# A change to a kernel

A Trainium2 kernel in raw Bass. Each change is traced through the code before it is run; then its result is given, and at the end why.

## The inputs

From the reference program:

~~~python
kernel_name = 'mk_xattn_ffn_d2_seqx_r4_63d3e3'
~~~

The reference program's inputs, by name, type and shape:

~~~text
x: float32 [4, 512, 256]
ctx_1024: float32 [4, 512, 256]
mask_Bx1xSxS2_ik0: int32 [4, 1, 512, 512]
L0_xattn_W_Q: float32 [256, 256]
L0_xattn_W_K: float32 [256, 256]
L0_xattn_W_V: float32 [256, 256]
L0_xattn_W_O: float32 [256, 256]
L0_ffn_ln1_g: float32 [256]
L0_ffn_ln1_b: float32 [256]
L0_ffn_ln2_g: float32 [256]
L0_ffn_ln2_b: float32 [256]
L0_ffn_wq: float32 [256, 256]
L0_ffn_bq: float32 [256]
L0_ffn_wk: float32 [256, 256]
L0_ffn_bk: float32 [256]
L0_ffn_wv: float32 [256, 256]
L0_ffn_bv: float32 [256]
L0_ffn_wo: float32 [256, 256]
L0_ffn_bo: float32 [256]
L0_ffn_gate_w: float32 [256, 8]
L0_ffn_gate_b: float32 [8]
L0_ffn_w1: float32 [8, 256, 1024]
L0_ffn_b1: float32 [8, 1024]
L0_ffn_w2: float32 [8, 1024, 256]
L0_ffn_b2: float32 [8, 256]
L1_xattn_Wq: float32 [256, 256]
L1_xattn_bq: float32 [256]
L1_xattn_Wk: float32 [256, 256]
L1_xattn_bk: float32 [256]
L1_xattn_Wv: float32 [256, 256]
L1_xattn_bv: float32 [256]
L1_xattn_Wo: float32 [256, 256]
L1_xattn_bo: float32 [256]
L1_ffn_Wg: float32 [256, 256]
L1_ffn_bg: float32 [256]
L1_ffn_We: float32 [8, 256, 256]
L1_ffn_be: float32 [8, 256]
~~~

## The kernel

This version passes the check below. Parts that the changes do not touch are left out, as marked.

~~~python
from contextlib import ExitStack
import numpy as np
import concourse.bass as bass
from concourse import mybir
F32 = mybir.dt.float32
BF16 = mybir.dt.bfloat16
I32 = mybir.dt.int32
U32 = mybir.dt.uint32
ALU = mybir.AluOpType
ACT = mybir.ActivationFunctionType
AX = mybir.AxisListType
P = 128
B, S, D, H = 4, 512, 256, 16
# ... lines 14 to 17 left out
NG = H // HG
# ... lines 19 to 33 left out
class Signal:
    def __init__(self, sem, per, lead=0):
        self.sem, self.per, self.lead = sem, per, lead
    def at(self, i, k=0):
        return i * self.per + (self.lead + k)
# ... lines 39 to 41 left out
class Memory:
    def __init__(self, nc, ctx):
        def sb(name, shape, dt=F32):
            return ctx.enter_context(nc.sbuf_tensor(name, shape, dt))
# ... lines 46 to 106 left out
        self.ps = ctx.enter_context(nc.psum_tensor("ps", [P, 8, 512], F32))
# ... lines 108 to 110 left out
        at = [0]
# ... lines 112 to 121 left out
            kw = dict(zip(names[1:], shape[1:]))
            return v.rearrange(f"p ({' '.join(names)}) -> p {' '.join(names)}", **kw)
        self.hn = take(self.r1, T * D, [T, D])
        self.hT = take(self.r1, C * S, [C, S])
        self.cin = take(self.r1, T * D, [T, D])
        self.cT = take(self.r1, C * S, [C, S])
        self.parts = [take(self.r1, PARTS * S // 2, [PARTS, S], BF16) for _ in range(2 * C)]
        self.res = [take(self.r1, S, [S]) for _ in range(2)]
        self.junk = [take(self.r1, S // 2, [S], BF16) for _ in range(8)]
        self.mint = take(self.r1, T * S, [T, S], I32)
        self.mbS = take(self.r1, T * S // 2, [T, S], BF16)
        self.mbT = take(self.r1, T * S // 2, [T, S], BF16)
        self.w1 = self.r1[:, :].rearrange("p (c e f) -> p c e f", c=C, e=E)
        at[0] = 0
        self.we = take(self.r1, C * E * D, [C, E, D])
        self.be = take(self.r1, E * D, [E, D])
        at[0] = 0
        self.probs = take(self.r2, T * HG * S, [T, HG, S])
        self.qst = [take(self.r2, HG * S // 2, [HG, S], BF16) for _ in range(NG)]
        self.kst = [take(self.r2, HG * S // 2, [HG, S], BF16) for _ in range(NG)]
        self.v = take(self.r2, B * NG * T * GW, [B, NG, T, GW])
        self.vg = [take(self.r2, T * HG * VW, [T, HG, VW]) for _ in range(2)]
        self.ot = take(self.r2, S, [S])
        self.o = take(self.r2, T * D, [T, D])
        self.oT = take(self.r2, C * S, [C, S])
        at[0] = 0
        self.w2 = take(self.r2, FT * E * D, [FT, E, D])
        self.b2 = take(self.r2, E * D, [E, D])
        gate_from = at[0]
        self.rnT = [take(self.r2, C * S, [C, S]), self.w[0][:, 2:4, :, :].rearrange("p i c d -> p i (c d)")]
        self.rn = take(self.r2, NT * D, [B, T, D])
        logits_from = at[0]
        self.logits = take(self.r2, T * D, [T, D])
        at[0] = gate_from
        self.at_row = take(self.r2, NT * P // 2, [NT, P], BF16)
        at[0] = logits_from
        self.at_slot = take(self.r2, NT * 3 * SLOTS // 2, [NT, 3, SLOTS], BF16)
        at[0] = 0
        self.exps = take(self.r2, T * D, [T, D])
        at[0] = gate_from
        self.xg = [take(self.r2, D, [D]) for _ in range(DEPTH)]
        self.xT = [take(self.r2, C * P, [C, P]) for _ in range(2)]
        self.mid = take(self.r2, F, [F])
        self.midT = take(self.r2, FT * P, [FT, P])
        self.y = [take(self.r2, D, [D]) for _ in range(DEPTH)]
        self.yg = self.r2[:, 0:NT * D].rearrange("p (t d) -> p t d", t=NT)
class Attention:
    def __init__(self, nc, stage, mem, dram, name, w, cross, norms, affine, cols, rows, masked, self_block,
                 fresh, rest, x_first=None):
        self.fresh, self.rest, self.x_first = fresh, rest, x_first
        self.mem, self.dram, self.name = mem, dram, name
        self.w, self.cross, self.norms, self.affine = mem.w[w], cross, norms, affine
        self.cols, self.rows, self.masked, self.self_block = cols, rows, masked, self_block
        self.used = []
        def sig(what, per, lead=0):
            self.used.append(stage.enter_context(nc.semaphore(f"{name}_{what}")))
            return Signal(self.used[-1], per, lead)
        self.passed = {eng: stage.enter_context(nc.semaphore(f"{name}_{eng}_passed")) for eng in ("dve", "pool")}
        self.stat = [sig(f"stat{n}", T) for n in range(norms)]
        self.aggr = [sig(f"aggr{n}", T) for n in range(norms)]
        self.scale = [sig(f"scale{n}", 2) for n in range(norms)]
        if norms == 2:
            self.first_norm = sig("first_norm", T)
        self.hn_ready = sig("hn_ready", T)
        self.hT_ps = sig("hT_ps", C)
        self.hT_ready = sig("hT_ready", C, C)
        if cross:
            self.c_loaded = sig("c_loaded", 16)
            self.cT_ps = sig("cT_ps", C, C)
            self.cT_ready = sig("cT_ready", C, C)
        self.qk_ps = sig("qk_ps", 2 * C, 2 * C)
        self.hi = sig("hi", 2 * C)
        self.r1 = sig("r1", 2 * C)
        self.midp = sig("midp", 2 * C)
        self.lo = sig("lo", 2 * C, 2 * C)
        self.stored = [sig(f"stored{n}", 16 * PARTS, 16 * PARTS) for n in range(2 * C)]
        self.v_ps = sig("v_ps", 2)
        self.v_ready = sig("v_ready", 2, 2)
        if masked:
            self.mask_loaded = sig("mask_loaded", 16)
            self.mbS_ready = sig("mbS_ready", 1)
            self.mbT_ready = sig("mbT_ready", 1)
        if fresh:
            self.preset = sig("preset", 1)
        self.stacks = [sig(f"stacks{s}", 32) for s in range(NG)]
        self.shift = [sig(f"shift{s}", 16) for s in range(NG)]
        self.s_ps = sig("s_ps", UNITS)
        self.s_max = sig("s_max", UNITS)
        self.cut = sig("cut", CUTS)
        self.m_ps = sig("m_ps", 1)
        self.m_sb = sig("m_sb", 1)
        self.st_ps = sig("st_ps", UNITS)
        self.p_exp = sig("p_exp", UNITS)
        self.vg_ready = sig("vg_ready", 1)
        self.pv = sig("pv", T, T)
        self.ot_sb = sig("ot_sb", 1, 1)
        self.ot_ps = sig("ot_ps", 1, 1)
        self.quotient = sig("quotient", QUOTIENT)
        self.oT_ps = sig("oT_ps", C)
        self.oT_sb = sig("oT_sb", C)
        self.op_ps = sig("op_ps", 2)
        self.op_used = sig("op_used", 2)
        if self_block:
            self.step = sig("step", 2 * STEPS)
            self.acc_ready = sig("acc_ready", 2)
            self.acc_stored = sig("acc_stored", 32, 32)
            self.x_done = self.step
        else:
            self.x_done = self.op_used if rows is None else sig("x_done", 2)
def each_batch(eng, body):
    with eng.Fori(0, B - 1) as b:
        body(b, b + 1)
    body(B - 1, None)
QK = 2 * C
def of_query(n):
    return n >= C
def bias_of(a, n):
    at = a.cols["qk"] + (C if not of_query(n) else 0) + n % C
    return a.mem.cols[:, at:at + 1]
def load_stacks(sp, a, b, g):
    for dst, src in ((a.mem.qst[g], a.dram["q"]), (a.mem.kst[g], a.dram["k"])):
        rows = src[b, g * GW:(g + 1) * GW, :, :].rearrange("(h r) t n -> (r t) h n", h=HG)
        sp.dma_start(dst[0:ROWS, :, :], rows).then_inc(a.stacks[g].sem, 16)
EARLY = (0, 1, 6, 7)
EACH = 4
def early_scores(pe, a, i):
    mem = a.mem
    for v in range(EACH * i, EACH * (i + 1)):
        if v == 0:
            pe.wait_ge(a.hT_ready.sem, a.hT_ready.at(B))
            pe.wait_ge(a.stacks[0].sem, 32)
            if a.fresh:
                pe.wait_ge(a.preset.sem, NG + 4)
        if v == 2:
            pe.wait_ge(a.v_ready.sem, a.v_ready.at(B))
        if v >= len(EARLY):
            pe.wait_ge(a.s_max.sem, v - len(EARLY) + 1)
        h, t = v // T, v % T
        pe.matmul(mem.ps[:, EARLY[v % len(EARLY)], :], mem.qst[0][0:ROWS, h, t * P:(t + 1) * P],
                  mem.kst[0][0:ROWS, h, :], start=True, stop=True).then_inc(a.s_ps.sem, 1)
def early_maxima(dve, a, i):
    for v in range(EACH * i, EACH * (i + 1)):
        maximum(dve, a, 0, v, EARLY[v % len(EARLY)])
def maximum(dve, a, G, v, bank):
    mem = a.mem
    h, t = v // T, v % T
    out = mem.m[:, 0, t, h:h + 1]
    if a.masked:
        wait_alone(dve, a.s_ps.sem, a.s_ps.at(G, v + 1), a.passed["dve"])
        ins = dve.tensor_tensor_reduce(mem.junk[bank], mem.ps[:, bank, :], mem.mbS[:, t, :], 1.0, FLOOR,
                                       ALU.add, ALU.max, out)
    else:
        dve.wait_ge(a.s_ps.sem, a.s_ps.at(G, v + 1))
# ... lines 275 to 283 left out
def project_vector(dve, a):
# ... lines 285 to 302 left out
    def statistics(b):
        for t in range(T):
            if a.norms == 2:
                dve.wait_ge(a.first_norm.sem, a.first_norm.at(b, t + 1))
            src = mem.x[:, b, t, :] if a.norms == 1 else mem.hn[:, t, :]
            dve.bn_stats(mem.stats[:, t, :], src).then_inc(a.stat[last].sem, 1)
# ... lines 309 to 311 left out
    def normalise(b):
# ... lines 313 to 315 left out
        for t in range(T):
            src = mem.x[:, b, t, :] if a.norms == 1 else mem.hn[:, t, :]
            dve.tensor_scalar(mem.hn[:, t, :], src, mem.mv[:, t, 0:1], mem.rstd[:, t:t + 1],
# ... lines 319 to 367 left out
    early = B - 1
    def start():
        dve.sem_inc(a.v_ready.sem, a.v_ready.lead)
        dve.sem_inc(a.lo.sem, a.lo.lead)
        if a.x_first is not None:
            dve.wait_ge(*a.x_first)
        if a.norms == 2:
            for b in range(early):
                statistics_first(b)
            dve.wait_ge(a.aggr[0].sem, a.aggr[0].at(early))
# ... lines 378 to 381 left out
    def rest_of_batches():
        for sem, value in a.rest:
            dve.wait_ge(sem, value)
        if a.norms == 2:
            dve.wait_ge(a.aggr[1].sem, a.aggr[1].at(1))
            for b in range(early, B):
# ... lines 388 to 391 left out
def project_gpsimd(pool, a):
# ... lines 393 to 414 left out
    if a.fresh:
# ... lines 416 to 479 left out
def project_tensor(pe, a):
# ... lines 481 to 498 left out
    def body(b, ahead):
# ... lines 500 to 512 left out
        for n in range(QK):
# ... lines 514 to 517 left out
            src = mem.hT if of_query(n) else kv
            pe.wait_ge(a.lo.sem, a.lo.at(b - 1, n + 1))
            for c in range(C):
                ins = pe.matmul(ps[:, 2 + n, :], a.w[:, 0 if of_query(n) else 1, c, (n % C) * P:(n % C + 1) * P],
                                src[:, c, :], start=(c == 0), stop=(c == C - 1))
# ... lines 523 to 539 left out
def project_sync(sp, a):
    mem = a.mem
    def context(b):
        if a.cross:
            sp.wait_ge(a.cT_ps.sem, a.cT_ps.at(b))
            sp.dma_start(mem.cin[:, :, :], a.dram["ctx"][b]).then_inc(a.c_loaded.sem, 16)
    def parts(b, n):
# ... lines 547 to 550 left out
        for i, (r0, r1) in enumerate(runs):
            if of_query(n):
                src = mem.parts[n][:, 0:r1 - r0, :]
            else:
                src = mem.parts[n][:, i:i + 1, :].to_broadcast([P, r1 - r0, S])
            sp.dma_start(out[:, r0:r1, :], src).then_inc(a.stored[n].sem, 16)
    def body(b, second):
        for n in range(QK):
            if n == QK - 1 and second is not None:
                context(second)
            parts(b, n)
    def begin():
        for n in range(QK):
            sp.sem_inc(a.stored[n].sem, a.stored[n].lead)
        context(0)
    def rest_of_batches():
        context(1)
        if a.masked:
            load_mask(sp, a, 0)
        with sp.Fori(0, B - 2) as b:
            body(b, b + 2)
        for n in range(QK):
            sp.wait_ge(a.stored[n].sem, a.stored[n].at(1))
        load_stacks(sp, a, 0, 0)
        load_stacks(sp, a, 0, 1)
        body(B - 2, None)
        body(B - 1, None)
    return begin, rest_of_batches
UNITS = T * HG
ROUND = NG * UNITS
LEAD = UNITS + 13
CUTS = 4
QUOTIENT, STEPS = 3, 3
DEEP = 3
ST, SB = 0, DEEP
OB = 2 * DEEP
MISC = OB + 1
NEXT_STAGE = (3, 5)
LAST_TURN, LAST_OUT = (2, 5), (3, 4)
LATE = 2
M_STEP, TURN_STEP = 7, 12
OUT_TURNS = (3, 5)
OUT_TILES = ((2, 2), (2, 3), (3, 2), (3, 3))
def before(b, n):
    n -= DEEP
    if n < 0:
        b = b - 1
        n = max(m for m in range(ROUND) if m % DEEP == (n + DEEP) % DEEP)
    return NG * b + n // UNITS, n % UNITS
def led(G, g, u):
    n = LEAD + u
    more = n // UNITS
# ... lines 603 to 609 stand in the diff
        sp.wait_ge(a.m_sb.sem, a.m_sb.at(G, 1))
        sp.dma_start(mem.qst[g][ROWS:KROWS, :, :], mem.mT[:, :]).then_inc(a.shift[g].sem, 16)
    def body(b, first, last):
        for g in range(NG):
            G = NG * b + g
            ahead = (b, g + 2) if g < 2 else (b + 1, g - 2)
            if not (last and g >= 2):
                if not (first and g < 2):
                    sp.wait_ge(a.st_ps.sem, a.st_ps.at(G - 1))
                load_stacks(sp, a, *ahead)
            if a.self_block and g == OUT_TILES[-1][0] and not first:
                store(b - 1)
            if not (last and g == NG - 1):
                shift(*((b, g + 1) if g < NG - 1 else (b + 1, 0)))
            if a.masked and g == 0 and not last:
                sp.wait_ge(a.mbS_ready.sem, a.mbS_ready.at(b, 1))
                load_mask(sp, a, b + 1)
            if meanwhile is not None:
                meanwhile(sp, b, g)
    def store(b):
        for k in range(2):
            sp.wait_ge(a.acc_ready.sem, a.acc_ready.at(b, k + 1))
            sp.dma_start(a.dram["acc"][b, :, 2 * k:2 * k + 2, :], mem.total_x[:, 2 * k:2 * k + 2, :])\
              .then_inc(a.acc_stored.sem, 16)
    if a.self_block:
        sp.sem_inc(a.acc_stored.sem, a.acc_stored.lead)
    for n in range(2 * C):
        sp.wait_ge(a.stored[n].sem, a.stored[n].at(B))
    shift(0, 0)
    body(0, True, False)
# ... lines 640 to 648 stand in the diff
        G = NG * b + g
        if not (type(b) is int and G < 2):
            wait_alone(pool, a.pv.sem, a.pv.at(G - 1), a.passed["pool"])
        pool.tensor_copy(mem.vg[g % 2][:, :, :, 0:DK],
                         mem.v[:, b, g, :, :].rearrange("p t (h d) -> p t h d", h=HG)).then_inc(a.vg_ready.sem, 1)
    pool.wait_ge(a.v_ready.sem, a.v_ready.at(B))
    for g in range(NG):
        gather(0, g)
    with pool.Fori(1, B) as b:
        for g in range(NG):
            gather(b, g)
def attend_scalar(act, a, meanwhile):
    mem = a.mem
    ps = mem.ps
    def exps(b, g, u):
        G = NG * b + g
        act.wait_ge(a.st_ps.sem, a.st_ps.at(G, u + 1))
        if u % HG == 0:
            act.wait_ge(a.pv.sem, a.pv.at(G - 1, u // HG + 1))
        act.activation(mem.probs[:, u // HG, u % HG, :], ps[:, ST + (UNITS * g + u) % DEEP, :], ACT.Exp,
                       scale=SCALE).then_inc(a.p_exp.sem, 1)
    def out_copy(G):
        act.wait_ge(a.pv.sem, a.pv.at(G, T))
        act.wait_ge(a.ot_ps.sem, a.ot_ps.at(G))
        act.activation(mem.ot, ps[:, OB, :], ACT.Copy).then_inc(a.ot_sb.sem, 1)
    def maxima(G, used=None):
        act.wait_ge(a.m_ps.sem, a.m_ps.at(G, 1))
        if used is not None:
            b, g = used
            act.wait_ge(a.shift[g].sem, a.shift[g].at(b, 16))
        act.activation(mem.mT[:, :], ps[0:PARTS * HG, MISC, 0:S // 2].bitcast(BF16), ACT.Copy)\
           .then_inc(a.m_sb.sem, 1)
    def oT_copy(b, c, bank=MISC):
        act.wait_ge(a.oT_ps.sem, a.oT_ps.at(b, c + 1))
        act.activation(mem.oT[:, c, :], ps[:, bank, :], ACT.Copy).then_inc(a.oT_sb.sem, 1)
    def body(b, first, last):
        for g in range(NG):
            G = NG * b + g
            for u in range(UNITS):
                exps(b, g, u)
                if g == 1 and not first and u in OUT_TURNS:
                    oT_copy(b - 1, OUT_TURNS.index(u))
                if u == LATE and not (first and g == 0):
                    out_copy(G - 1)
                if u == M_STEP and not (last and g == NG - 1):
# ... lines 694 to 701 left out
    meanwhile()
    for c in range(C):
        oT_copy(B - 1, c, LAST_TURN[c])
def attend_tensor(pe, a, meanwhile):
# ... lines 706 to 734 left out
    def products(G, g, kt):
# ... lines 736 to 742 left out
        ins.then_inc(a.pv.sem, 1)
# ... lines 744 to 803 left out
    pe.sem_inc(a.pv.sem, a.pv.lead)
# ... lines 805 to 819 left out
    meanwhile()
# ... lines 821 to 825 left out
def attend_vector(dve, a, meanwhile, beside=None):
# ... lines 827 to 853 left out
    def residual(b, k, bank=MISC):
# ... lines 855 to 858 left out
        if not a.self_block:
# ... lines 860 to 862 left out
            if row is not None:
                dve.wait_ge(a.op_used.sem, a.op_used.at(b, k + 1))
                dve.tensor_tensor(x, x, row, ALU.add).then_inc(a.x_done.sem, 1)
# ... lines 866 to 877 left out
        dve.wait_ge(a.acc_stored.sem, a.acc_stored.at(b))
        dve.tensor_tensor(y, x, u, ALU.add).then_inc(a.acc_ready.sem, 1)
        wait_alone(dve, a.acc_ready.sem, a.acc_ready.at(b, k + 1), a.passed["dve"])
        dve.tensor_copy(x, u).then_inc(a.step.sem, 1)
    def mask_for_scores(b):
        if type(b) is not int or b:
            wait_alone(dve, a.st_ps.sem, a.st_ps.at(NG * b), a.passed["dve"])
        dve.tensor_copy(mem.mbT[:, :, :], mem.mbS[:, :, :]).then_inc(a.mbT_ready.sem, 1)
    def body(b, first, last):
        for g in range(NG):
            G = NG * b + g
            if a.masked and g == 0 and not first:
                mask_for_scores(b)
            for u in range(UNITS):
                unit = led(G, g, u)
                if unit is not None:
                    led_group, s, v = unit
                    if a.masked and (s, v) == (0, 0):
                        mask_for_maxima(dve, a, b + 1)
                    maximum(dve, a, led_group, v, led_bank(UNITS * g + u))
                    if v == UNITS - 1:
                        split(led_group)
                if u == TURN_STEP + 1 and not (first and g == 0):
                    normalise(G - 1, b if g else b - 1, (g - 1) % NG, first)
                if not first and (g, u - 1) in OUT_TILES[1::2]:
                    residual(b - 1, OUT_TILES[1::2].index((g, u - 1)))
                if last and (g, u) == NEXT_STAGE:
                    meanwhile()
    if a.masked:
        mask_for_scores(0)
    split(0)
    for v in range(LEAD - UNITS):
        maximum(dve, a, 1, v, led_bank(UNITS - LEAD + v))
    body(0, True, False)
    with dve.Fori(1, B - 1) as b:
        body(b, False, False)
    body(B - 1, False, True)
    normalise(B * NG - 1, B - 1, NG - 1, False)
    if beside is not None:
        dve.wait_ge(a.oT_ps.sem, a.oT_ps.at(B))
        beside()
    for k in range(2):
        residual(B - 1, k, LAST_OUT[k])
    dve.wait_ge(a.x_done.sem, a.x_done.at(B))
CHOICE = 2 * T + 2
DEPTH = 6
# ... lines 924 to 934 stand in the diff
            return Signal(self.used[-1], per, lead)
        self.passed = {eng: stage.enter_context(nc.semaphore(f"{name}_{eng}_passed")) for eng in ("dve", "pool")}
        self.stat = sig("stat", T)
        self.aggr = sig("aggr", T)
        self.scale = sig("scale", 2)
        self.rn_ready = sig("rn_ready", 1)
        self.rn_stored = sig("rn_stored", 16)
        self.rnT_ps = sig("rnT_ps", C, C)
        self.rnT_ready = sig("rnT_ready", C, C)
        self.g_ps = sig("g_ps", 2)
        self.logit = sig("logit", 2, 2)
        self.choice = sig("choice", CHOICE)
        if hidden is None:
            self.ntop = sig("ntop", 1)
            self.exps = sig("exps", T, T)
        self.route = sig("route", 1)
        self.onehot = sig("onehot", 1)
        self.counts = sig("counts", 1)
        self.placed = sig("placed", 1)
        self.tokens = sig("tokens", 1)
        self.experts = sig("experts", 1)
        self.routed = sig("routed", 1)
        leads = [16 * earlier * len(range(j, SLOTS, DEPTH)) for j in range(DEPTH)]
        self.gathered = [Signal(gathered[j], 16, leads[j]) for j in range(DEPTH)]
        self.stored = [Signal(scattered[j], 16) for j in range(DEPTH)] if hidden is not None else \
            [sig(f"stored{j}", 16) for j in range(DEPTH)]
        self.tx_ps = sig("tx_ps", 1)
        self.xT_ready = sig("xT_ready", 1, 2)
        self.h_ps = sig("h_ps", 2)
        self.mid_ready = sig("mid_ready", 2, 2)
        self.tm_ps = sig("tm_ps", 2, 2)
        self.midT_ready = sig("midT_ready", 2, 2)
        self.y_ps = sig("y_ps", 1, 2)
        self.y_sum = sig("y_sum", 1, 2)
        if hidden is None:
            self.y_ready = sig("y_ready", 1)
        if hidden is not None:
            self.acc_loaded = sig("acc_loaded", 16)
        self.fetched = [Signal(sem, 16 * T) for sem in fetched] if fetched else [sig(f"fetched{b}", 16) for b in range(B)]
        self.x_ready = sig("x_ready", 1)
        if hidden is None:
            self.out_stored = sig("out_stored", 16)
def gate_vector(dve, m):
    mem = m.mem
    ps = mem.ps
# ... lines 980 to 993 left out
    def body(b):
        if m.hidden is None:
# ... lines 996 to 1004 left out
        if m.hidden is None:
# ... lines 1006 to 1014 left out
    early = B - 1
    def start():
        dve.sem_inc(m.logit.sem, m.logit.lead)
        for b in range(early):
# ... lines 1019 to 1021 left out
    def between():
        for b in range(1, early):
            normalise(b)
    def rest_of_batches():
        for b in range(early, B):
            statistics(b)
        body(0)
        for b in range(early, B):
# ... lines 1030 to 1040 left out
def gate_scalar(act, m):
    mem = m.mem
    ps = mem.ps
    def turned(b):
        for c in range(C):
            act.wait_ge(m.rnT_ps.sem, m.rnT_ps.at(b, c + 1))
            if b == 1 and c == 0:
                act.wait_ge(m.x_done.sem, m.x_done.at(B))
# ... lines 1049 to 1057 left out
    def body(b):
        if b + 1 < B:
            turned(b + 1)
        if m.hidden is None:
# ... lines 1062 to 1065 left out
    def begin():
        act.sem_inc(m.rnT_ready.sem, m.rnT_ready.lead)
        if m.hidden is None:
# ... lines 1069 to 1104 left out
def route_vector(dve, m):
# ... lines 1106 to 1108 left out
    def then(ins):
        done[0] += 1
        ins.then_inc(m.route.sem, 1)
        dve.wait_ge(m.route.sem, done[0])
# ... lines 1113 to 1124 left out
    if m.hidden is None:
# ... lines 1126 to 1128 left out
    then(dve.tensor_scalar(mem.total[:, :], total, 1.0 / P, None, ALU.mult))
    then(dve.tensor_tensor(mem.under[:, :, :], along(mem.total[:, :], NT), across(mem.count[:, 0:NT], E), ALU.is_gt))
    then(dve.tensor_reduce(mem.need[:, :], mem.under[:, :, :], AX.X, ALU.add))
    then(dve.tensor_tensor(mem.needs[:, :, :], mem.upto[:, :, :], across(mem.need[:, :], E), ALU.mult))
    then(dve.tensor_reduce(mem.end[:, :], mem.needs[:, :, :], AX.X, ALU.add))
    then(dve.tensor_tensor(mem.start[:, :], mem.end[:, :], mem.need[:, :], ALU.subtract))
    then(dve.scalar_tensor_tensor(mem.place[:, :, :], across(mem.start[:, :], NT), float(P), rank, ALU.mult, ALU.add))
    then(dve.tensor_tensor(mem.place[:, :, :], mem.place[:, :, :], mem.onehot[:, :, :], ALU.mult))
    then(dve.tensor_reduce(mem.pos[:, :], mem.place[:, :, :], AX.X, ALU.add))
    then(dve.tensor_copy(mem.pos_u[:, :], mem.pos[:, :]))
    then(dve.tensor_scalar(mem.row_u[:, :], mem.pos_u[:, :], P - 1, None, ALU.bitwise_and))
    then(dve.tensor_copy(mem.row_f[:, :], mem.row_u[:, :]))
    then(dve.tensor_tensor(mem.pos[:, :], mem.pos[:, :], mem.row_f[:, :], ALU.subtract))
    dve.tensor_tensor(mem.at_row[:, :, :], along(mem.row_f[:, :], P), across(mem.count[:, 0:P], NT), ALU.is_equal)
    then(dve.tensor_tensor(mem.at_slot[:, :, 2, :], along(mem.pos[:, :], SLOTS), across(mem.first_row[:, :], NT),
# ... lines 1144 to 1147 left out
    then(dve.tensor_tensor(mem.more[:, :, :], along(mem.count[:, 0:SLOTS], E), across(mem.end[:, :], SLOTS),
                           ALU.is_ge))
    then(dve.tensor_reduce(mem.slot_f[:, :], mem.more[:, :, :], AX.X, ALU.add))
# ... lines 1151 to 1153 left out
    then(dve.tensor_scalar(mem.token_f[:, :], tile, float(P), None, ALU.mult))
    then(dve.tensor_tensor(mem.token_f[:, :], number, mem.token_f[:, :], ALU.add))
    dve.tensor_copy(mem.source[:, :], mem.token_f[:, :]).then_inc(m.routed.sem, 1)
    if m.hidden is None:
        return
    then(dve.tensor_scalar(mem.filled[:, :], filled, -float(ABSENT), float(ABSENT), ALU.mult, ALU.add))
    then(dve.tensor_tensor(mem.filled[:, :], mem.filled[:, :], mem.token_f[:, :], ALU.add))
# ... lines 1161 to 1195 left out
def expert_gpsimd(pool, m, done=()):
    mem = m.mem
    def gather(s):
        if s >= DEPTH:
            pool.wait_ge(m.tx_ps.sem, m.tx_ps.at(s - DEPTH, 1))
        pool.indirect_dma_start(mem.xg[s % DEPTH], None, m.dram["rows"],
                                bass.IndirectOffsetOnAxis(ap=mem.source[:, s:s + 1], axis=0))\
            .then_inc(m.gathered[s % DEPTH].sem, 16)
# ... lines 1204 to 1208 left out
        for sem in (*stage.used, *stage.passed.values()):
            pool.sem_clear(sem)
    if m.hidden is None:
# ... lines 1212 to 1214 left out
        for t in range(NT):
            pool.indirect_dma_start(mem.yg[:, t, :], None, m.dram["slots"],
                                    bass.IndirectOffsetOnAxis(ap=mem.pos_u[:, t:t + 1], axis=0))\
                .then_inc(m.fetched[t // T].sem, 16)
# ... lines 1219 to 1227 left out
def expert_scalar(act, m):
# ... lines 1229 to 1233 left out
    def turned(s, j):
        act.wait_ge(m.tx_ps.sem, m.tx_ps.at(s, 1))
        act.wait_ge(m.y_ps.sem, m.y_ps.at(s - 1))
        if m.hidden is None:
# ... lines 1238 to 1245 left out
    def hidden(s):
# ... lines 1247 to 1255 left out
    def body(s, j, i):
        if m.hidden is not None:
            hidden(s)
        if follows(s, 2):
            turned(s + 2, j + 2)
        if m.hidden is None:
# ... lines 1262 to 1266 left out
def expert_vector(dve, m):
# ... lines 1268 to 1272 left out
    def hidden(s):
# ... lines 1274 to 1287 left out
    def body(s, j, i):
        if m.hidden is not None and follows(s, 1):
            hidden(s + 1)
        out(s, j, i)
    if m.hidden is not None:
        hidden(0)
    each_slot(dve, body)
TX, UP, TM, DOWN = (0, 6), (1, 2), (3, 4), (5, 7)
def expert_tensor(pe, m):
# ... lines 1297 to 1301 left out
    pe.wait_ge(m.routed.sem, 2 if m.hidden is not None else 1)
    def turn_in(s, j, i):
        pe.wait_ge(m.gathered[j].sem, m.gathered[j].at(i, 16))
# ... lines 1305 to 1319 left out
            if f % 4 == 0:
                pe.wait_ge(m.mid_ready.sem, m.mid_ready.at(s, f // 4 + 1))
            ins = pe.transpose(ps[:, TM[f // 4], (f % 4) * P:(f % 4 + 1) * P], mem.mid[:, f * P:(f + 1) * P],
                               mem.ident[:, :])
            if f % 4 == 3:
                ins.then_inc(m.tm_ps.sem, 1)
    def down(s, j, e):
        pe.wait_ge(m.y_sum.sem, m.y_sum.at(s - 1))
        if m.hidden is None:
            pe.wait_ge(m.xT_ready.sem, m.xT_ready.at(s, 1))
            for c in range(C):
                w = mem.we[:, c, bass.ds(e, 1), :].rearrange("p e d -> p (e d)")
                ins = pe.matmul(ps[:, DOWN[j % 2], 0:D], mem.xT[j % 2][:, c, :], w, start=(c == 0), stop=(c == C - 1))
        else:
            for f in range(FT):
                if f % 4 == 0:
                    pe.wait_ge(m.midT_ready.sem, m.midT_ready.at(s, f // 4 + 1))
                w = mem.w2[:, f, bass.ds(e, 1), :].rearrange("p e d -> p (e d)")
                ins = pe.matmul(ps[:, DOWN[j % 2], 0:D], mem.midT[:, f, :], w, start=(f == 0), stop=(f == FT - 1))
        ins.then_inc(m.y_ps.sem, 1)
    held = {}
    def expert(s, j):
        if j not in held:
            held[j] = expert_of(pe, m, s)
        return held[j]
    def body(s, j, i):
        if j == 0:
            held.clear()
        ahead = 0
        if m.hidden is not None:
            ahead = 1
            if follows(s, 1):
                expert(s + 1, j + 1)
            turn_mid(s)
            if follows(s, 1):
                up(s + 1, j + 1, expert(s + 1, j + 1))
        down(s, j, expert(s, j))
        if j < DEPTH - 1 and follows(s, ahead + 1):
            expert(s + ahead + 1, j + ahead + 1)
        if follows(s, 2):
            turn_in(s + 2, (j + 2) % DEPTH, i + (j + 2) // DEPTH)
    turn_in(0, 0, 0)
    turn_in(1, 1, 0)
    pe.wait_ge(*m.weights)
    if m.hidden is not None:
# ... lines 1365 to 1384 stand in the diff
        for b in range(B):
            sp.dma_start(mem.x[:, b, :, :], m.dram["acc"][b]).then_inc(m.acc_loaded.sem, 16)
    if meanwhile is not None:
        sp.wait_ge(m.h_ps.sem, m.h_ps.at(SLOTS))
        meanwhile()
    if m.hidden is not None:
        all_stored(sp, m)
        y = m.dram["y"].rearrange("(b t p) d -> b p t d", b=B, t=T)
        for b in range(B):
            sp.dma_start(mem.yg[:, b * T:(b + 1) * T, :], y[b]).then_inc(m.fetched[b].sem, 16)
    else:
        def store(s, j, i):
            sp.wait_ge(m.y_ready.sem, m.y_ready.at(s, 1))
            sp.dma_start(m.dram["slots"][bass.ds(s * P, P), :], mem.y[j]).then_inc(m.stored[j].sem, 16)
        each_slot(sp, store)
    if out is not None:
        for b in range(B):
            sp.wait_ge(m.x_ready.sem, b + 1)
            sp.dma_start(out[b].rearrange("(t p) d -> p t d", p=P), mem.x[:, b, :, :]).then_inc(m.out_stored.sem, 16)
        sp.wait_ge(m.out_stored.sem, 16 * B)
def combine_vector(dve, m, between=()):
    mem = m.mem
    if m.hidden is not None:
        dve.wait_ge(m.acc_loaded.sem, 16 * B)
    for b in range(B):
        dve.wait_ge(m.fetched[b].sem, m.fetched[b].at(1))
        if m.hidden is not None:
            ins = dve.tensor_tensor(mem.x[:, b, :, :], mem.x[:, b, :, :], mem.yg[:, b * T:(b + 1) * T, :], ALU.add)
        else:
            for t in range(T):
                ins = dve.scalar_tensor_tensor(mem.x[:, b, t, :], mem.yg[:, b * T + t, :], mem.prob[:, b, t:t + 1],
                                               mem.x[:, b, t, :], ALU.mult, ALU.add)
        ins.then_inc(m.x_ready.sem, 1)
        if b < len(between):
            if b == 0:
                dve.wait_ge(m.x_ready.sem, 1)
            between[b]()
WA, WB, WC = 0, 1, 0
def program(nc, x, ctx_in, mask, wa, wb, wc, cols, rows, b1c, b2, gate0, w1, w2, gate1, we, be, out):
    dram = {
        "ctx": ctx_in.rearrange("b (t p) d -> b p t d", p=P),
        "mask": mask.rearrange("b o (t p) k -> b p (o t) k", p=P),
        "q": nc.dram_tensor("q_parts", (B, D, TERMS, S), BF16, kind="Internal").ap(),
        "k": nc.dram_tensor("k_parts", (B, D, TERMS, S), BF16, kind="Internal").ap(),
        "acc": nc.dram_tensor("residual", (B, P, T, D), F32, kind="Internal").ap(),
        "rows": nc.dram_tensor("token_rows", (NT * P, D), F32, kind="Internal").ap(),
        "slots": nc.dram_tensor("slot_rows", (SLOTS * P, D), F32, kind="Internal").ap(),
        "y": nc.dram_tensor("expert_rows", (NT * P, D), F32, kind="Internal").ap(),
    }
    with ExitStack() as ctx:
        mem = Memory(nc, ctx)
        x_first, x_rest, weights_a, loaded, setup = (ctx.enter_context(nc.semaphore(n)) for n in (
            "x_first", "x_rest", "weights_a", "loaded", "setup"))
        weights = [ctx.enter_context(nc.semaphore(f"weights{i}")) for i in range(2)]
        gathered, scattered, fetched = ([ctx.enter_context(nc.semaphore(f"{what}{j}")) for j in range(n)] for what, n in (
            ("gathered", DEPTH), ("scattered", DEPTH), ("me1_fetched", B)))
        tokens = [(mem.x[:, b, :, :], x[b].rearrange("(t p) d -> p t d", p=P)) for b in range(B)]
        first = [(mem.rows[:, :, :], rows[0]), (mem.b1c[:, :], b1c), (mem.w[WB][:, :, :, :], wb),
                 (mem.gate[:, :, 0:E], gate0)]
        second = [(mem.w[WC][:, :, :, :], wc), (mem.gate[:, :, :], gate1), (mem.rows[:, :, :], rows[1])]
        def load_first(sp):
            sp.dma_start(mem.cols[:, :], cols).then_inc(weights_a, 16)
            sp.dma_start(mem.w[WA][:, :, :, :], wa).then_inc(weights_a, 16)
        def load_tokens(sp):
            for b in range(1, B):
                sp.dma_start(*tokens[b]).then_inc(x_rest, 16)
        def constants(pool):
            pool.memset(mem.neghalf[:, :], -0.5).then_inc(setup, 1)
            pool.memset(mem.ident[:, :], 0.0).then_inc(setup, 1)
            pool.memset(mem.identb[:, :], 0.0).then_inc(setup, 1)
            pool.memset(mem.ones[:, :], 1.0).then_inc(setup, 1)
            pool.memset(mem.tri[:, :], 1.0).then_inc(setup, 1)
            pool.iota(mem.count_i[:, :], [[1, P]], base=0, channel_multiplier=0).then_inc(setup, 1)
            pool.iota(mem.number_i[:, :], [[1, 1]], base=0, channel_multiplier=1).then_inc(setup, 1)
            pool.wait_ge(setup, 7)
            for eye in (mem.ident, mem.identb):
                pool.affine_select(out=eye[:, :], in_=eye[:, :], compare_op=ALU.not_equal, fill=1.0, base=0,
                                   pattern=[[-1, P]], channel_multiplier=1).then_inc(setup, 1)
            pool.affine_select(out=mem.tri[:, :], in_=mem.tri[:, :], compare_op=ALU.is_gt, fill=0.0, base=0,
                               pattern=[[1, P]], channel_multiplier=-1).then_inc(setup, 1)
            pool.tensor_copy(mem.count[:, :], mem.count_i[:, :]).then_inc(setup, 1)
            pool.tensor_copy(mem.number[:, :], mem.number_i[:, :]).then_inc(setup, 1)
        def other_loads(sp, b, g):
            if type(b) is int and b == 0:
                dst, src = first[g]
                sp.dma_start(dst, src).then_inc(loaded, 16)
        def first_weights(sp, b, g):
            G = NG * b + g
            sp.dma_start(mem.w1.rearrange("p c e f -> p (c e) f")[:, G, :],
                         w1.rearrange("p c e f -> p (c e) f")[:, G, :]).then_inc(weights[0], 16)
        def all_weights(sp, b, g):
            G = NG * b + g
            sp.dma_start(mem.we.rearrange("p c e d -> p (c e) d")[:, G, :],
                         we.rearrange("p c e d -> p (c e) d")[:, G, :]).then_inc(weights[1], 16)
            if type(b) is int and b == 0:
                some = slice(g * E // NG, (g + 1) * E // NG)
                sp.dma_start(mem.be[:, some, :], be[:, some, :]).then_inc(weights[1], 16)
        pieces = [(mem.b2, b2)] + [(mem.w2[:, f, :, :], w2[:, f, :, :]) for f in range(FT)]
        layer0, layer1 = (loaded, 16 * len(first)), (loaded, 16 * (len(first) + len(second)))
        with ExitStack() as again:
            xa0 = Attention(nc, again, mem, dram, "xa0", WA, True, 1, None, {"qk": 0}, None, True, False, True,
                            ((x_rest, 16 * (B - 1)), (weights_a, 32)), (x_first, 16))
            sa0 = Attention(nc, again, mem, dram, "sa0", WB, False, 2, 12, {"qk": 4}, 0, False, True, False,
# ... lines 1488 to 1497 stand in the diff
                sp.dma_start(*tokens[0]).then_inc(x_first, 16)
                begin, rest = project_sync(sp, xa0)
                begin()
                load_first(sp)
                load_tokens(sp)
                rest()
                attend_sync(sp, xa0, other_loads)
# ... lines 1505 to 1511 stand in the diff
                attend_sync(sp, xa1, all_weights)
                combine_sync(sp, me1, out, loaded, ())
            @block.gpsimd
            def _(pool):
                constants(pool)
                project_gpsimd(pool, xa0)
                attend_gpsimd(pool, xa0)
                project_gpsimd(pool, sa0)
                attend_gpsimd(pool, sa0)
                gate_gpsimd(pool, me0)
                expert_gpsimd(pool, me0, (xa0, sa0))
                project_gpsimd(pool, xa1)
                attend_gpsimd(pool, xa1)
                gate_gpsimd(pool, me1)
                expert_gpsimd(pool, me1)
            @block.scalar
            def _(act):
                begin, rest = project_scalar(act, xa0)
                begin()
                act.wait_ge(weights_a, 32)
                rest()
                begin, rest = project_scalar(act, sa0)
                attend_scalar(act, xa0, begin)
                rest()
                begin, rest = gate_scalar(act, me0)
                attend_scalar(act, sa0, begin)
                rest()
                expert_scalar(act, me0)
                begin, rest = project_scalar(act, xa1)
                begin()
                rest()
                begin, rest = gate_scalar(act, me1)
                attend_scalar(act, xa1, begin)
                rest()
                expert_scalar(act, me1)
            @block.vector
            def _(dve):
                def last_values(a):
                    dve.wait_ge(a.vg_ready.sem, a.vg_ready.at(B * NG))
                start, begin, rest = project_vector(dve, xa0)
                start()
                begin()
                rest()
                start, begin, rest = project_vector(dve, sa0)
                attend_vector(dve, xa0, lambda: (start(), begin()))
                rest()
                start, begin, between, rest = gate_vector(dve, me0)
                attend_vector(dve, sa0, lambda: (start(), last_values(sa0), begin()), between)
                rest()
                route_vector(dve, me0)
                expert_vector(dve, me0)
                start, begin, rest = project_vector(dve, xa1)
                combine_vector(dve, me0, (start, begin))
                rest()
                start, begin, between, rest = gate_vector(dve, me1)
                attend_vector(dve, xa1, lambda: (start(), last_values(xa1), begin()), between)
# ... lines 1568 to 1572 left out
            def _(pe):
                pe.wait_ge(setup, 12)
                begin, rest = project_tensor(pe, xa0)
                begin()
                pe.wait_ge(weights_a, 32)
                rest()
                begin, rest = project_tensor(pe, sa0)
                attend_tensor(pe, xa0, begin)
                pe.wait_ge(*layer0)
                rest()
                begin, rest = gate_tensor(pe, me0)
                attend_tensor(pe, sa0, begin)
                rest()
                route_tensor(pe, me0)
                expert_tensor(pe, me0)
                begin, rest = project_tensor(pe, xa1)
# ... lines 1589 to 1592 left out
                attend_tensor(pe, xa1, begin)
# ... lines 1594 to 1596 left out
def kernel(**inputs):
# ... lines 1598 to 1602 left out
    def weights(names, turned):
# ... lines 1604 to 1610 left out
    arrays = {
        "x": a["x"], "ctx": a["ctx_1024"], "mask": a["mask_Bx1xSxS2_ik0"],
        "wa": weights(["L0_xattn_W_Q", "L0_xattn_W_K", "L0_xattn_W_V", "L0_xattn_W_O"], True),
        "wb": weights([f0 + "wq", f0 + "wk", f0 + "wv", f0 + "wo"], False),
        "wc": weights([x1 + "Wq", x1 + "Wk", x1 + "Wv", x1 + "Wo"], True),
# ... lines 1616 to 1637 left out
~~~

## The check

Each version is built for the chip and then run in the instruction-level simulator with its race detector on. The run must end, and the outputs must be finite and agree with the reference within bounds. A version can fail by a data race, a semaphore race, a deadlock, NaN or inf, wrong values, a read of memory that it has not written, or a refusal by the build. The simulator fills memory that was never written with NaN and refuses most reads of bytes that still belong to an earlier tile.

## Change 1, to the kernel above

~~~diff
--- before.py
+++ after.py
@@ -603,7 +603,7 @@
     return (G + more, (g + more) % NG, n % UNITS) if type(G) is not int or G + more < B * NG else None
 def led_bank(n):
     return SB + n % ROUND % DEEP
-def attend_sync(sp, a, meanwhile):
+def attend_sync(sp, a, meanwhile, then=None):
     mem = a.mem
     def shift(b, g):
         G = NG * b + g
@@ -640,9 +640,10 @@
     with sp.Fori(1, B - 1) as b:
         body(b, False, False)
     body(B - 1, False, True)
+    if then is not None:
+        then()
     if a.self_block:
         store(B - 1)
-        sp.wait_ge(a.acc_stored.sem, a.acc_stored.at(B))
 def attend_gpsimd(pool, a):
     mem = a.mem
     def gather(b, g):
@@ -924,11 +925,11 @@
 ABSENT = 2 * NT * P
 class Mixture:
     def __init__(self, nc, stage, mem, dram, name, affine, gate_width, row, hidden, b2, weights, loads,
-                 x_done, space, gathered, earlier, scattered=None, fetched=None):
+                 x_done, space, acc_stored, gathered, earlier, scattered=None, fetched=None):
         self.mem, self.dram, self.name, self.affine = mem, dram, name, affine
         self.width, self.row, self.hidden, self.b2 = gate_width, row, hidden, b2
         self.weights, self.loads = weights, loads
-        self.space, self.x_done = space, x_done
+        self.space, self.x_done, self.acc_stored = space, x_done, acc_stored
         self.used = []
         def sig(what, per, lead=0):
             self.used.append(stage.enter_context(nc.semaphore(f"{name}_{what}")))
@@ -1365,20 +1366,19 @@
         up(0, 0, expert_of(pe, m, 0))
     each_slot(pe, body)
     pe.wait_ge(m.y_sum.sem, m.y_sum.at(SLOTS))
+def last_weights(sp, m):
+    sp.wait_ge(*m.space)
+    for dst, src in m.loads:
+        sp.dma_start(dst, src).then_inc(m.weights[0], 16)
 def combine_sync(sp, m, out, loaded, next_loads, meanwhile=None):
     mem = m.mem
-    early = len(m.loads) // (B + 1)
     rows = m.dram["rows"].rearrange("(b t p) d -> b p t d", b=B, t=T)
     for b in range(B):
-        for dst, src in m.loads[b * early:(b + 1) * early]:
-            if b == 0:
-                sp.wait_ge(*m.space)
-            sp.dma_start(dst, src).then_inc(m.weights[0], 16)
         sp.wait_ge(m.rn_ready.sem, m.rn_ready.at(b, 1))
         sp.dma_start(rows[b], mem.rn[:, b, :, :]).then_inc(m.rn_stored.sem, 16)
-    for dst, src in m.loads[B * early:]:
-        sp.dma_start(dst, src).then_inc(m.weights[0], 16)
     sp.wait_ge(m.y_sum.sem, m.y_sum.at(DEPTH))
+    if m.hidden is not None:
+        sp.wait_ge(m.acc_stored.sem, m.acc_stored.at(B))
     for dst, src in next_loads:
         sp.dma_start(dst, src).then_inc(loaded, 16)
     if m.hidden is not None:
@@ -1488,10 +1488,10 @@
                             (layer0,))
             me0 = Mixture(nc, ctx, mem, dram, "me0", 16, E, 4, F, mem.b2,
                           (weights[0], 16 * (C * E + len(pieces))), pieces,
-                          sa0.x_done, (sa0.pv.sem, sa0.pv.at(B * NG)), gathered, 0, scattered=scattered)
+                          sa0.x_done, (sa0.pv.sem, sa0.pv.at(B * NG)), sa0.acc_stored, gathered, 0, scattered=scattered)
         xa1 = Attention(nc, ctx, mem, dram, "xa1", WC, True, 1, None, {"qk": 8}, 2, False, False, True, (layer1,))
         me1 = Mixture(nc, ctx, mem, dram, "me1", None, D, 4, None, mem.be, (weights[1], 16 * (C * E + NG)), (),
-                      xa1.x_done, None, gathered, 1, fetched=fetched)
+                      xa1.x_done, None, None, gathered, 1, fetched=fetched)
         with nc.Block() as block:
             @block.sync
             def _(sp):
@@ -1505,7 +1505,7 @@
                 begin, rest = project_sync(sp, sa0)
                 begin()
                 rest()
-                attend_sync(sp, sa0, first_weights)
+                attend_sync(sp, sa0, first_weights, lambda: last_weights(sp, me0))
                 begin, rest = project_sync(sp, xa1)
                 combine_sync(sp, me0, None, loaded, second, begin)
                 rest()
~~~

### Trace

1. The diff, in order.
- `attend_sync` gains `then`, called after `body(B - 1, False, True)` and before `store(B - 1)`.
- The final `sp.wait_ge(a.acc_stored.sem, a.acc_stored.at(B))` is removed.
- `Mixture` gains the argument `acc_stored`.
- `last_weights` is new. It waits on `m.space`, then issues all of `m.loads` (`b2` and the `w2` pieces, in `r2`), incrementing `weights[0]`.
- `combine_sync` drops its interleaved loads. It waits on `acc_stored.at(B)` after `y_sum.at(DEPTH)` when `hidden` is set.
- `me0` receives `sa0.acc_stored` and `me1` receives None. The sync block passes `last_weights(sp, me0)` to `sa0`.

2. Arguments. The positional order is now `x_done, space, acc_stored, gathered, earlier`. `me0` passes `sa0.x_done, (pv...), sa0.acc_stored, gathered, 0`. `me1` passes `xa1.x_done, None, None, gathered, 1`. Both match. `me1` has `hidden` None, so its None is never dereferenced, and its `loads` were `()`. The lambda reads `me0`, which is bound before the block. The other `attend_sync` calls leave `then` at None.

3. Count on `weights[0]`. `first_weights` runs once for each of 16 values of G, since B = 4 and NG = 4 (`OUT_TILES` reaches g = 3). The nine pieces are `b2` plus FT = 8. The PE target is `16 * (C * E + len(pieces))`: with C * E = 16 this is 16 * 25 = 400. The issued sum is 256 + 144 = 400. It closes.

4. Is the `r2` region free once `sa0.pv` reaches `at(16)` = 16 * 4 + 4 = 68? `w2` takes FT * E * D = 8 * 8 * 256 = 16384 words, and `b2` 2048 more, so it ends at 18432. In the attention layout `probs` is 8192 words, the four `qst` and four `kst` take 8192 more and end at 16384, and `v` spans 16384 to 20480. The region thus touches `probs`, the stacks and the first half of `v`; `vg`, `ot`, `o` and `oT` lie above it. The last `products` follows all score matmuls on PE, and the Trainium skill states that matmuls complete in program order. PE must have met `p_exp`, the stacks, the shifts and `vg_ready`, so the exponentials and the gathers from `v` precede it. The earlier load is covered by its own `space` wait.

5. Can `last_weights` deadlock before `store(B - 1)`? `pv` for the last group needs stacks, shifts, maxima and `vg`. SP has issued all of these in `body(B - 1)`, together with `store(B - 2)` at g = 2. The DVE residual of batch 3 waits for `acc_stored.at(3)` = 3 * 32 + 32 = 128, which is the lead plus batches 0 to 2. It does not need the last store. DVE's `meanwhile` at (3, 5) starts gate work, and `rn` has a slot per batch, so no printed line there needs SP to empty one. No cycle appears.

6. What did the removed wait cover? `store(B - 1)` issues two DMAs from `mem.total_x`, each adding 16 to `acc_stored`, from 128 to 160. Formerly SP stood at `wait_ge(acc_stored, 160)` before it stored any `rn`. Everything that depended on `rn_stored` therefore came after the last two completions. SP now goes on directly to the `rn` stores. The Trainium skill says DMA completion is not FIFO per issuing engine.

7. Is the later read-back of `acc` safe? In `combine_sync` the loads `sp.dma_start(mem.x[:, b, :, :], m.dram["acc"][b])` come after the moved wait. If that wait is passed at 160, both stores have landed. The DRAM read-after-write is ordered. `total_x` is declared in unprinted lines, so an alias of it cannot be judged.

8. Who else touches `sa0.acc_stored`? `sig` appends it to `self.used`: `self.used.append(stage.enter_context(...))`. GpSimd calls `expert_gpsimd(pool, me0, (xa0, sa0))`, whose body runs `for sem in (*stage.used, *stage.passed.values()): pool.sem_clear(sem)`. So the pool clears `sa0.acc_stored`. The five lines before that loop are not printed. The clear stands after the definition of `gather` and before the code split on `m.hidden`, on a queue downstream of routing.

9. Was the clear ordered before the change? Yes: SP waited for 160, then stored `rn`; the pool's gathers read `dram["rows"]` and so need those stores. The chain is acc DMAs, SP wait, `rn` DMA, `rn_stored`, pool clear. Both increments and the last wait preceded the clear.

10. The order after the change. SP issues the `acc` stores, then the `rn` stores, and stops at `y_sum.at(DEPTH)` = 6 + 2 = 8, which is six expert tiles done. Only then does it wait for `acc_stored >= 160`. Routing and the first gathers need only the `rn` rows. Does any printed wait bring knowledge of SP's wait at 160 to the pool? SP's next signals are the `second` loads on `loaded` and `acc_loaded`, consumed by later stages. Gathers with s >= DEPTH wait only on `tx_ps`. None carries it. The two completions of `store(B - 1)` have no other waiter either, since DVE's last wait is 128. The clear is therefore unordered with the moved wait.

11. By value: if the pool clears when the gathers begin, the counter goes from 160 to 0 while the first experts run. SP reaches its wait after six tiles and sees 0. Nothing raises it to 160 again as `sa0.acc_stored`. The `again` stack has also closed, so `xa1` may hold the same semaphore, and foreign increments could meet the wait. A hang is thus the second consequence, behind the unordered clear.

12. Can the unprinted lines save it? They are unchanged, and formerly needed no order against SP after `y_sum`. Later SP work on `xa1` semaphores needs the clear to be early, which agrees with a clear near the first gathers.

13. Weighing. The weight loads, the counts and the `acc` read-back hold. The fault is `pool.sem_clear` on `sa0.acc_stored` against the moved wait. The clear runs before SP reaches that wait, so a detector should name the unordered clear before any hang ends the run. The forecast is a semaphore race, with deadlock as the alternative.

Verdict before the run: it fails with a semaphore race (chance of passing: 6 in 100).

### Result

The version deadlocked.

~~~text
DeadlockException: Deadlock detected!
simulate(): machine quiescent with 5 timeline(s) still parked — deadlock:
  The program has branches, so an instruction said to be still to come may never run.
  Core 0: SP is stuck at I-588 (DMACopy, kernel.py:1383): sa0_acc_stored (Sem222) is 0 and must be >= 160. Everything found on this core that adds to it has run; SP I-577 (DMACopy, kernel.py:632) is the last in program order.
  Core 0: PL is stuck at I-1532 (EventSemaphore, just before kernel.py:403): xa1_aggr0 (Sem219) is 0 and must be >= 4. DVE I-9008 (BNStatsAggregate, kernel.py:311) would add 1, but comes 9 instructions after I-8997, where DVE is stuck; 7 more instructions would add to it.
  Core 0: DVE is stuck at I-8997 (EventSemaphore, just before kernel.py:1412): me0_acc_loaded (Sem250) is 0 and must be >= 64. SP I-591 (DMACopy, kernel.py:1386) would add 16, but comes 3 instructions after I-588, where SP is stuck; 3 more instructions would add to it.
  Core 0: PE is stuck at I-17127 (EventSemaphore, just before kernel.py:496): xa1_v_ready (Sem201) is 0 and must be >= 2. DVE I-9000 (EventSemaphore, just before kernel.py:308) would add 2, but comes 2 instructions after I-8997, where DVE is stuck; 4 more instructions would add to it.
  Core 0: ACT is stuck at I-4791 (EventSemaphore, just before kernel.py:447): xa1_cT_ps (Sem213) is 2 and must be >= 3. PE I-17131 (Matmult, kernel.py:496) would add 1, but comes 4 instructions after I-17127, where PE is stuck; 3 more instructions would add to it.
~~~

## Trying a fix

Step 11 found this fault: SP's I-588 at line 1383 sees `sa0_acc_stored` at 0, needing 160, because GpSimd's clear came first; the four other parked engines follow. The moved wait must precede the last `rn` store, whose completion the gathers need and which keeps the clear behind it.

~~~diff
--- before.py
+++ after.py
@@ -1376,8 +1376,8 @@
     for b in range(B):
         sp.wait_ge(m.rn_ready.sem, m.rn_ready.at(b, 1))
+        if m.hidden is not None and b == B - 1:
+            sp.wait_ge(m.acc_stored.sem, m.acc_stored.at(B))
         sp.dma_start(rows[b], mem.rn[:, b, :, :]).then_inc(m.rn_stored.sem, 16)
     sp.wait_ge(m.y_sum.sem, m.y_sum.at(DEPTH))
-    if m.hidden is not None:
-        sp.wait_ge(m.acc_stored.sem, m.acc_stored.at(B))
     for dst, src in next_loads:
         sp.dma_start(dst, src).then_inc(loaded, 16)
~~~

SP passes 160 before it issues the fourth `rn` store, so a clear that follows all of `rn_stored` follows the wait and both increments. The last weight loads and three `rn` stores still precede the wait. `acc` is read back later still. The residual risk is an unprinted alias of `total_x`, or a clear that likely, but not visibly, waits for all four stores. The unchanged kernel's order supports the repair. Chance of passing: 88 in 100.

The patched version passed the check.

The run confirms that the deadlock is gone with the wait ahead of the fourth `rn` store; the patched version was not run on a chip. The patch cures the fault. It gives up part of the deferral: the fourth `rn` store, and the gathers that need its rows, now follow both last `acc` completions. That the pool's clear waits for all four `rn` stores rests on left-out lines, though the first paragraph of the try states it flatly.

## Why change 1 failed

The deciding rule comes from the code: `pool.sem_clear(sem)` discards a count whose wait is still to come. Before the change the wait stood inside `attend_sync`, ahead of every `rn` store, and so ahead of a clear that waits for those stores. A chip would likely hang too (not run): even if the clear preceded the last two increments, at most 32 would remain.

The trace in hindsight. Steps 8, 9 and 11 reached the real cause. Step 10 looked only for an order from SP's wait to the clear; if the clear stands ahead of the first gathers, as step 11 supposes, the gathers and `y_sum` order it before the moved wait, so the two are not unordered. Step 13 went wrong in the ranking: "a detector should name the unordered clear before any hang ends the run". The run ended in the hang, and no race was named.

The printed code pointed to the hang. `sem_clear` removes the count, no printed line after `store(B - 1)` adds to `sa0.acc_stored`, and once the clear comes before the wait, 160 cannot return as that count, whichever side of the last two increments the clear falls on. Step 11 called that "the second consequence", though by its own value count it needed no particular order between the clear and those increments.

Step 5 misplaced one call: `OUT_TILES[-1][0]` is 3, so `store(B - 2)` runs at g = 3, not at g = 2. It also counts the maxima and `vg` among what SP issued, but DVE and GpSimd make those. Its argument about the count of 128 depends on neither.

To carry over. When a wait is moved later, find every clear of that semaphore and check that none can fall between the increments that the wait counts, or between them and the wait. If a clear does and no later line restores the count, the wait can never be met.
